# First two FFN segments: summing the weight-group partial down-projections on VectorE in SBUF, with renumbered evacuation and residual counts

A Trainium2 kernel in raw Bass, reviewed for correctness before it was run.

## The reference

~~~python
import numpy as np
import jax
import jax.numpy as jnp
def _softmax(x, axis=-1):
    return jax.nn.softmax(x, axis=axis)
def _gelu(x):
    return jax.nn.gelu(x, approximate=True)
def _silu(x):
    return jax.nn.silu(x)
def _sigmoid(x):
    return jax.nn.sigmoid(x)
def _layernorm(x, axis=-1, eps=1e-05):
    m = jnp.mean(x, axis=axis, keepdims=True)
    v = jnp.var(x, axis=axis, keepdims=True)
    return (x - m) / jnp.sqrt(v + eps)
def _scatter_add(tgt, idx, src, axis=0):
    return tgt.at[idx].add(src)
def _segment_sum(src, seg, n):
    return jax.ops.segment_sum(src, seg, n)
kernel_name = 'mk_macaron_d1_jaxref_r8_c6a4de'
def setup_inputs(seed: int=0):
    np.random.seed(seed)
    _w = jnp.asarray
    def _L0_attn_setup():
        import jax, jax.numpy as jnp
        import numpy as np
        EPS = 1e-05
        NUM_HEADS = 16
        def _linear_attention(x, Wq, Wk, Wv, Wo, bo):
            B, L, E = x.shape
            H = NUM_HEADS
            D = E // H
            q = (x @ Wq.T).reshape(B, L, H, D)
            k = (x @ Wk.T).reshape(B, L, H, D)
            v = (x @ Wv.T).reshape(B, L, H, D)
            phi_q = jax.nn.elu(q) + 1.0
            phi_k = jax.nn.elu(k) + 1.0
            pq = jnp.moveaxis(phi_q, 1, 0)
            pk = jnp.moveaxis(phi_k, 1, 0)
            vt = jnp.moveaxis(v, 1, 0)
            S0 = jnp.zeros((B, H, D, D), x.dtype)
            z0 = jnp.zeros((B, H, D), x.dtype)
            def step(carry, inp):
                S, z = carry
                pq_t, pk_t, v_t = inp
                S = S + pk_t[..., :, None] * v_t[..., None, :]
                z = z + pk_t
                num = jnp.einsum('bhd,bhde->bhe', pq_t, S)
                den = jnp.sum(pq_t * z, axis=-1, keepdims=True) + EPS
                return ((S, z), num / den)
            (_, _), out = jax.lax.scan(step, (S0, z0), (pq, pk, vt))
            out = jnp.moveaxis(out, 0, 1).reshape(B, L, E)
            return out @ Wo.T + bo
        key = jax.random.key(seed)
        ks = jax.random.split(key, 6)
        B, L, E = (4, 512, 128)
        s = 1.0 / np.sqrt(E)
        return {'x': jax.random.normal(ks[0], (B, L, E), jnp.float32), 'Wq': jax.random.normal(ks[1], (E, E), jnp.float32) * s, 'Wk': jax.random.normal(ks[2], (E, E), jnp.float32) * s, 'Wv': jax.random.normal(ks[3], (E, E), jnp.float32) * s, 'Wo': jax.random.normal(ks[4], (E, E), jnp.float32) * s, 'bo': jnp.zeros((E,), jnp.float32)}
    _L0_attn_in = _L0_attn_setup()
    def _L0_ffn_setup():
        import jax, jax.numpy as jnp
        import numpy as np
        NUM_EXPERTS = 8
        HIDDEN = 128
        FFN = 512
        BATCH = 2
        SEQ = 256
        key = jax.random.key(seed)
        k_x, k_g, k_u, k_d = jax.random.split(key, 4)
        scale_in = 1.0 / np.sqrt(HIDDEN)
        scale_mid = 1.0 / np.sqrt(FFN)
        return {'hidden_states': jax.random.normal(k_x, (BATCH, SEQ, HIDDEN), dtype=jnp.float32), 'Wg': jax.random.normal(k_g, (NUM_EXPERTS, HIDDEN, FFN), dtype=jnp.float32) * scale_in, 'Wu': jax.random.normal(k_u, (NUM_EXPERTS, HIDDEN, FFN), dtype=jnp.float32) * scale_in, 'Wd': jax.random.normal(k_d, (NUM_EXPERTS, FFN, HIDDEN), dtype=jnp.float32) * scale_mid}
    _L0_ffn_in = _L0_ffn_setup()
    _d = {'L0_attn_x': _L0_attn_in['x'], 'L0_attn_Wq': _L0_attn_in['Wq'], 'L0_attn_Wk': _L0_attn_in['Wk'], 'L0_attn_Wv': _L0_attn_in['Wv'], 'L0_attn_Wo': _L0_attn_in['Wo'], 'L0_attn_bo': _L0_attn_in['bo'], 'L0_ffn_Wg': _L0_ffn_in['Wg'], 'L0_ffn_Wu': _L0_ffn_in['Wu'], 'L0_ffn_Wd': _L0_ffn_in['Wd']}
    _x0 = _d['L0_attn_x']
    _d['L0_attn_x'] = jax.random.normal(jax.random.fold_in(jax.random.key(seed), 1), (8, 1024, 128), dtype=_x0.dtype)
    del _x0
    return _d
def reference(L0_attn_x, L0_attn_Wq, L0_attn_Wk, L0_attn_Wv, L0_attn_Wo, L0_attn_bo, L0_ffn_Wg, L0_ffn_Wu, L0_ffn_Wd):
    def _L0_attn_ref(x, Wq, Wk, Wv, Wo, bo):
        import jax, jax.numpy as jnp
        import numpy as np
        EPS = 1e-05
        NUM_HEADS = 16
        def _linear_attention(x, Wq, Wk, Wv, Wo, bo):
            B, L, E = x.shape
            H = NUM_HEADS
            D = E // H
            q = (x @ Wq.T).reshape(B, L, H, D)
            k = (x @ Wk.T).reshape(B, L, H, D)
            v = (x @ Wv.T).reshape(B, L, H, D)
            phi_q = jax.nn.elu(q) + 1.0
            phi_k = jax.nn.elu(k) + 1.0
            pq = jnp.moveaxis(phi_q, 1, 0)
            pk = jnp.moveaxis(phi_k, 1, 0)
            vt = jnp.moveaxis(v, 1, 0)
            S0 = jnp.zeros((B, H, D, D), x.dtype)
            z0 = jnp.zeros((B, H, D), x.dtype)
            def step(carry, inp):
                S, z = carry
                pq_t, pk_t, v_t = inp
                S = S + pk_t[..., :, None] * v_t[..., None, :]
                z = z + pk_t
                num = jnp.einsum('bhd,bhde->bhe', pq_t, S)
                den = jnp.sum(pq_t * z, axis=-1, keepdims=True) + EPS
                return ((S, z), num / den)
            (_, _), out = jax.lax.scan(step, (S0, z0), (pq, pk, vt))
            out = jnp.moveaxis(out, 0, 1).reshape(B, L, E)
            return out @ Wo.T + bo
        return _linear_attention(x, Wq, Wk, Wv, Wo, bo)
    def _L0_ffn_ref(hidden_states, Wg, Wu, Wd):
        import jax, jax.numpy as jnp
        import numpy as np
        NUM_EXPERTS = 8
        HIDDEN = 128
        FFN = 512
        BATCH = 2
        SEQ = 256
        B, S, H = hidden_states.shape
        x = hidden_states.reshape(-1, H)
        def expert_step(acc, w):
            wg, wu, wd = w
            h = jax.nn.silu(x @ wg) * (x @ wu)
            return (acc + h @ wd, None)
        acc, _ = jax.lax.scan(expert_step, jnp.zeros_like(x), (Wg, Wu, Wd))
        return acc.reshape(B, S, H)
    x = L0_attn_x
    x = x + 0.5 * _L0_ffn_ref(_layernorm(x, axis=-1), L0_ffn_Wg, L0_ffn_Wu, L0_ffn_Wd)
    x = x + _L0_attn_ref(_layernorm(x, axis=-1), L0_attn_Wq, L0_attn_Wk, L0_attn_Wv, L0_attn_Wo, L0_attn_bo)
    x = x + 0.5 * _L0_ffn_ref(_layernorm(x, axis=-1), L0_ffn_Wg, L0_ffn_Wu, L0_ffn_Wd)
    return x
_drawn_inputs = setup_inputs
def setup_inputs(seed=0):
    import zlib
    import numpy as np
    out = dict(_drawn_inputs(seed))
    spreads = {'L0_attn_bo': (0.0, 0.1)}
    factors = {'L0_attn_Wq': 4.188}
    for name, (base, spread) in spreads.items():
        noise = np.random.default_rng([zlib.crc32(name.encode()), seed]).standard_normal(out[name].shape)
        drawn = base * np.exp(spread * noise) if base else spread * noise
        out[name] = jnp.asarray(drawn.astype(out[name].dtype))
    for name, factor in factors.items():
        out[name] = (out[name] * factor).astype(out[name].dtype)
    return out
~~~

## The kernel before

This version passed the check below.

Parts that the change does not touch are left out, as marked.

~~~python
from collections import defaultdict
from contextlib import ExitStack
import concourse.bass as bass
from concourse import mybir
P = 128
F32 = mybir.dt.float32
F16 = mybir.dt.float16
BF16 = mybir.dt.bfloat16
I32 = mybir.dt.int32
ALU = mybir.AluOpType
ACT = mybir.ActivationFunctionType
AX = mybir.AxisListType
LN_EPS = 1e-5
ATT_EPS = 1e-5
HEADS = 16
W_EXP = 4
MIN_EXP = 40
H_EXP = 2 * (7 + W_EXP + 1) - 15
EXP_MASK = 0x7F800000
LAG = 4
ATT_STEP = 102
NORM_LEAD = 15
OWED = {-3: 1, -2: 2, -1: 3, 0: 4, 1: 1, 2: -1, 3: -1, 4: -1, 5: -1}
QUIET = range(-4, 1)
TURNED = 8
SPARE = 680
ROWS_FROM = 20
def macaron_program(nc, x_d, wq_d, wk_d, wv_d, wo_d, bo_d, wg_d, wu_d, wd_d, out_d):
    B, L, E = x_d.shape
    X, _, FF = wg_d.shape
    D = E // HEADS
    T = 512
    TT = T // P
    BB = L // T
    NB = B * BB
    SL = FF // P
    NC = X * SL
    NP = 4
    CUTS = (0, NC // NP, 2 * NC // NP, NC)
    NZ = len(CUTS) - 1
    assert E == P and BB == 2 and FF % P == 0 and L % T == 0 and X % NP == 0
    MAXIMA = [(-1, "w_diag", 1), (1, "w_scale", 1), (4, "w_max", (0, 1)), (5, "w_max", (1, 1)),
# ... lines 43 to 45 left out
    WARM = (22, 4, 9)
    SPREADS = [(1, 1), (10, 2), (25, 3)]
    LATE = {("g", 1): 0, ("u", 1): 1, ("d", 0): 2, ("d", 1): 6, ("g", 2): 12, ("u", 2): 13, ("g", 3): 14, ("u", 3): 15, ("d", 2): 17}
    VECTOR_LOW = {(w, x): SL * x + (16 if x >= 4 else 8) + v for w, v in (("g", -5), ("u", -4), ("d", 1)) for x in range(4 - (w == "d"), X)}
# ... lines 50 to 52 left out
    segs = [(f, b * BB + j) for f, b in order for j in range(BB)]
    seg_of = {fb: s for s, fb in enumerate(segs)}
    NS = len(segs)
    NU = NS * NC
    parts = [(s, CUTS[z], CUTS[z + 1]) for z in range(NZ) for s in range(2)] + [(s, 0, NC) for s in range(2, NS - 1)]
    parts += [(NS - 1, 0, ROWS_FROM), (NS - 1, ROWS_FROM, NC)]
    units = [(s, c) for s, c0, c1 in parts for c in range(c0, c1)]
    starts, ends_at, u = [], [], 0
    for s, c0, c1 in parts:
        starts.append(u)
        u += c1 - c0
        ends_at.append(u)
    seg_end = {s: u for (s, _, _), u in zip(parts, ends_at)}
    NE = len(parts)
    NF, N_ALL = seg_end[0], seg_end[1]
    assert B == 8 and len(seg_of) == 2 * NB
    pe_at, act_at, dve_at, pool_at, sp_at = (defaultdict(list) for _ in range(5))
    load, pair, held = defaultdict(int), {}, {}
    def room(t, n):
        share = {t: min(n, SPARE - load[t])}
        if share[t] < min(n, 192):
            return None
        while sum(share.values()) < n:
            t += 1
            share[t] = min(n - sum(share.values()), SPARE)
            if load[t] + share[t] > SPARE:
                return None
        return share
    def vector(t, kind, i, n, two=False):
# ... lines 82 to 93 left out
    def gpsimd(t, kind, i, units):
# ... lines 95 to 98 left out
        return t + units
    def take(t, kind, i, then=None):
        while t in held or t + 1 in held or (then and room(t + 1, T + 64) is None):
            t += 1
# ... lines 103 to 108 left out
    def layer_norm(t, i, of):
        t = vector(t, of + "stats", i, SPARE)
        t = vector(t, of + "aggr", i, SPARE // 2)
        pool_at[t].append((of + "rstd", i))
        t = max(t + 2, normed[of])
        for j in range(TT):
            act_at[t + j].append((of + "norm", TT * i + j))
        act_at[t + TT].append((of + "hi", i))
        t = gpsimd(t + TT + 1, of + "lo", i, 1)
        sp_at[t].append((of + "T", i))
        normed[of] = t
        return t + 1
    evacs = []
    def results(t, e):
        evacs.append((t - 1, "down", e))
        t = vector(t, "turn", e, T + 64)
        sp_at[t].append(("turn_out", e))
        pool_at[t + 3 if e > 3 else NF + 2 * e].append(("resid", e))
        return t + 6
    load.update({t: -(T + 64) for t in range(NF)})
    def first_use(x):
        return units.index((0, SL * x))
    for x in range(X):
        for w, lead in (("g", -6), ("u", -5), ("d", 0)):
            t = LATE.get((w, x), max(first_use(x) + lead, 0))
            if x or w == "d":
                act_at[t].append(("w" + w + "_hi", x))
                if (w, x) in VECTOR_LOW:
                    dve_at[VECTOR_LOW[w, x]].append(("w" + w + "_lo", x))
                    load[VECTOR_LOW[w, x]] += SPARE
                else:
                    pool_at[t].append(("w" + w + "_lo", x))
    for t, kind, i in MAXIMA:
        dve_at[t].append((kind, i))
        load[t] += SPARE
    for t, i in SPREADS:
        held[t - 1] = held[t] = ("spread", i)
        pe_at[t].append(("spread", i))
    def blocks_of(b):
        return range(b * BB, (b + 1) * BB)
    for s, (f, blk) in enumerate(segs):
        if s == 1:
            pe_at[1].append(("norm_T", 1))
            act_at[1].append(("xn_hi", 1))
            dve_at[1].append(("xn_lo", 1))
            load[1] += T + 64
            normed[""] = NF
            for e in range(2):
                results(ends_at[e] + LAG + 1, e)
            for e in range(2, 2 * NZ - 1):
                results(ends_at[e] + LAG + 1, e)
        elif s > 1:
            layer_norm(NC * s - NORM_LEAD, s, "")
        if 0 < s < NS - 1:
            t = results(seg_end[s] + LAG + 1, s + 2 * NZ - 2)
        elif s:
            results(ends_at[NE - 2] + LAG + 1, NE - 2)
            t = NU + LAG
            dve_at[t].append(("resid", 0))
        if f == 2:
            sp_at[t].append(("out", s + 2 * NZ - 2 + (s == NS - 1)))
    t = NF - 10
    for i in range(2):
        t = vector(t + 3, "watt_max", i, SPARE)
    for i in range(2):
        t = vector(t + 1, "watt_diag", i, SPARE)
    t = take(t + 1, "watt_spread", 0, "watt_scale")
# ... lines 176 to 264 left out
    FIRST, LAST = -1, NU + LAG + 8
# ... lines 266 to 284 left out
    with ExitStack() as ctx:
        def sb(name, shape, dt=F32):
            return ctx.enter_context(nc.sbuf_tensor(name, shape, dt))
# ... lines 288 to 292 left out
        NR = 3
# ... lines 294 to 307 left out
        NHF = 4
# ... lines 309 to 311 left out
        NH = 8
# ... lines 313 to 315 left out
        NX = 2
# ... lines 317 to 339 left out
        G, U, DN, Q, K, V, O = (0, 3, 6), (1, 4, 7), (2, 5, 8), 9, 10, 11, 12
# ... lines 341 to 348 left out
        psum = [ctx.enter_context(nc.psum_tensor(f"bank{i}", [P, T], F32)) for i in range(8)]
        NG, NUP = 3, 3
        gate_ps, up_ps, down_ps, misc_ps = psum[0:3], psum[3:6], psum[6], psum[7]
        rep_d = nc.dram_tensor("rep_scratch", (B, 2, P, L), F32, kind="Internal").ap()
        term_d = nc.dram_tensor("term_scratch", (B, D, P, P), F32, kind="Internal").ap()
        turn_d = nc.dram_tensor("turn_scratch", (NE + NB, T, E), F32, kind="Internal").ap()
        rden_d = nc.dram_tensor("rden_scratch", (B, HEADS, L), F32, kind="Internal").ap()
        sems = {}
        def sem(name):
            if name not in sems:
                sems[name] = ctx.enter_context(nc.semaphore(name))
# ... lines 360 to 370 left out
        def by_vector(w, x):
            return x == 0 and w != "d" or (w, x) in VECTOR_LOW
        def low_of(w, x):
            return sem(f"w{w}_lo" if by_vector(w, x) else f"w{w}_lo_pool")
        def low_count(w, x):
            return sum(by_vector(w, y) == by_vector(w, x) for y in range(x + 1))
        SPREAD = [(0, 2), (2, 1), (3, 3), (6, 3)]
# ... lines 378 to 381 left out
        def _(sp):
            def load_x(blk):
                sp.dma_start(x_block(blk), block_rows(x_rows, blk)).then_inc(sem(f"x_in{blk}"), 16)
            def turn_out(kind, i, to):
                sp.wait_ge(sem("turn"), evac[kind, i])
                for k in range(P // Q32):
                    sp.dma_start(turn_d[to, :, cols(k, Q32)].rearrange("(s p) n -> p s n", p=Q32),
# ... lines 389 to 411 left out
            for n in range(FIRST, LAST):
                for kind, i in sp_at[n]:
                    if kind == "T":
                        sp.wait_ge(sem("lo"), i - 1)
                        if i >= NX:
                            sp.wait_ge(sem("up"), seg_end[i - NX])
                        sp.dma_start_transpose(xn[:, i % NX, :, :].rearrange("p h (t q) -> p (h t) q", q=P),
                                               half_tok[:, i % 2, :, :].rearrange("p h n -> p (h n)")
# ... lines 420 to 464 left out
                        sp.dma_start(rden, src.to_broadcast([HEADS, D, L])).then_inc(sem("rden_load"), 16)
                    elif kind == "watt_turn":
                        sp.wait_ge(sem("watt_lo"), 4)
                        sp.dma_start_transpose(watt_turned[:, :, :], watt_half.rearrange("p h n -> p (h n)")
                                               ).then_inc(sem("watt_turned"), 16)
                    elif kind == "turn_out":
                        turn_out("down", i, i)
                    elif kind == "wo_turn_out":
                        turn_out("wo", i, NE + i)
                    elif kind == "out":
                        blk = segs[parts[i][0]][1]
                        if i < NE - 1:
                            sp.wait_ge(sem("resid"), 16 * (i + 1))
                            sp.dma_start(block_rows(out_rows, blk), x_block(blk)).then_inc(sem("out"), 16)
                        else:
                            for done, t in ((1, slice(0, 2)), (2, slice(2, 4))):
                                sp.wait_ge(sem("resid_last"), done)
                                sp.dma_start(block_rows(out_rows, blk)[:, t, :], x_block(blk)[:, t, :]).then_inc(sem("out"), 16)
            sp.wait_ge(sem("out"), 16 * (NB + 1))
        @block.tensor
        def _(pe):
            def take_turn(kind, i):
                before = turn[kind, i] - 1
                if before >= 0:
                    was, k = turns[before]
# ... lines 490 to 505 left out
            def gate_high(n):
# ... lines 507 to 510 left out
                elif c == 0:
                    pe.wait_ge(sem("lo_first"), 2) if s == 1 else pe.wait_ge(sem(f"xn_T{i}"), 16 * (s // NX))
                if s == 0 and c % SL == 0:
                    pe.wait_ge(sem("wg_hi"), c // SL + 1)
# ... lines 515 to 518 left out
            def gate_low(n):
                s, c = units[n]
                if s == 0 and c % SL == 0:
                    pe.wait_ge(low_of("g", c // SL), low_count("g", c // SL))
                pe.matmul(gate_ps[n % NG][:, :], wg_lo[:, cols(c, P)], xn_hi[:, s % NX, :], start=False, stop=True
                          ).then_inc(sem("gate"), 1)
            def up(n):
# ... lines 526 to 529 left out
                if n >= NF + NUP:
                    pe.wait_ge(sem("h_lo"), n - NUP - NF + 1)
                elif n >= NUP:
                    pe.wait_ge(sem("h"), n - NUP + 1)
                pe.matmul(bank[:, :], wu_hi[:, cols(c, P)], xn_hi[:, i, :], start=True, stop=False)
                pe.matmul(bank[:, :], wu_hi[:, cols(c, P)], xn_lo[:, i, :], start=False, stop=False)
                if s == 0 and c % SL == 0:
                    pe.wait_ge(low_of("u", c // SL), low_count("u", c // SL))
                pe.matmul(bank[:, :], wu_lo[:, cols(c, P)], xn_hi[:, i, :], start=False, stop=True).then_inc(sem("up"), 1)
            def down(n):
                s, c = units[n]
                i = n % NH
                pe.wait_ge(sem("h_lo"), n - NF + 1) if n >= NF else pe.wait_ge(sem("h_lo_first"), n + 1)
                if s == 0 and c % SL == 0:
                    pe.wait_ge(sem("wd_hi"), c // SL + 1)
                if n == 0:
                    pe.wait_ge(sem("lo_first"), 2)
                if n and n in starts:
                    pe.wait_ge(sem("down_evac"), starts.index(n))
                first, last = n in starts, n + 1 in ends_at
                if n >= starts[-1]:
                    if n == starts[-1]:
                        pe.wait_ge(sem("wo_evac"), NB)
                    for half in range(2):
                        made = down_rows(n, half)
                        if n == NU - 1:
                            made.then_inc(sem("down_rows"), 1)
                    if n < NU - 1:
                        made.then_inc(sem("down"), 1)
                    return
                pe.matmul(down_ps[:, :], wd_hi[:, cols(c, P)], h_hi[:, i, :], start=first, stop=False)
                pe.matmul(down_ps[:, :], wd_hi[:, cols(c, P)], h_lo[:, i, :], start=False, stop=False)
                if s == 0 and c % SL == 0:
                    pe.wait_ge(low_of("d", c // SL), low_count("d", c // SL))
                pe.matmul(down_ps[:, :], wd_lo[:, cols(c, P)], h_hi[:, i, :], start=False, stop=last
                          ).then_inc(sem("down"), 1)
            def down_rows(n, half):
                c, i = units[n][1], n % NH
# ... lines 568 to 633 left out
        def _(act):
            def norm(blk, t, k, out):
                act.activation(xn_tok[:, k // 2, cols(t, P)], x_tok[:, blk * TT + t, :], ACT.Identity,
                               bias=shift[:, k, t:t + 1], scale=rstd[:, k, t:t + 1]).then_inc(sem(out), 1)
            def weight_high(w, hi, raw, of, x):
                z = (x >= 2) + (x >= 4)
# ... lines 640 to 642 left out
                if not by_vector(w, x):
                    act.activation(raw[:, cols(x, FF)], raw[:, cols(x, FF)], ACT.Copy, scale=scale[of[z]]
                                   ).then_inc(sem(f"w{w}_scaled"), 1)
            def silu(n):
                act.wait_ge(sem("gate"), n + 1)
                if n >= 3:
                    act.wait_ge(sem("h"), n - 2)
                act.activation(silu_sb[:, n % 3, :], gate_ps[n % NG][:, :], ACT.Silu, scale=unscale[G[group(n)]]
                               ).then_inc(sem("silu"), 1)
            def high(n):
                act.wait_ge(sem("h"), n + 1)
                if n >= NH:
                    act.wait_ge(sem("down"), n - NH + 1)
                act.activation(h_hi[:, n % NH, :], up_ps[n % NUP][:, :] if n >= NF else h_sb(n), ACT.Copy).then_inc(sem("h_hi"), 1)
            def down_evac(e):
                act.wait_ge(sem("down"), ends_at[e])
                if e:
                    act.wait_ge(sem("turn"), evac["down", e] - 1)
                act.wait_ge(sem("out_scale"), min(e // 2, NZ) + 1)
                act.activation(down_sb[:, :], down_ps[:, :], ACT.Copy, scale=out_scale[min(e // 2, NZ)]).then_inc(sem("down_evac"), 1)
            act.wait_ge(sem("pool_half"), 1)
            act.activation(warm[:, :], minus_half[:, :], ACT.Silu)
            act.wait_ge(sem("shift"), 1)
            for t in range(TT):
                norm(0, t, 0, "norm")
            act.wait_ge(sem("norm_T"), 1)
            act.activation(xn_hi[:, 0, :], down_ps[:, :], ACT.Copy).then_inc(sem("xn_hi"), 1)
            weight_high("g", wg_hi, raw_g, G, 0)
            weight_high("u", wu_hi, raw_u, U, 0)
            for n in range(FIRST, LAST):
                if n - LAG in ends_at[:-1]:
                    down_evac(ends_at.index(n - LAG))
                if 0 <= n < NU:
                    silu(n)
                if 0 <= n - 1 < NU:
                    high(n - 1)
                for kind, i in act_at[n]:
                    if kind == "wg_hi":
                        weight_high("g", wg_hi, raw_g, G, i)
                    elif kind == "wu_hi":
                        weight_high("u", wu_hi, raw_u, U, i)
                    elif kind == "wd_hi":
                        weight_high("d", wd_hi, raw_d, DN, i)
                    elif kind == "norm":
                        k, t = divmod(i, TT)
                        if t == 0:
                            act.wait_ge(sem("shift"), k + 1)
                            act.wait_ge(sem("lo"), k - 2) if k > 2 else act.wait_ge(sem("norm_T"), k)
                        norm(segs[k][1], t, k % 2, "norm")
                    elif kind == "xn_hi":
                        act.wait_ge(sem("norm_T"), i + 1)
                        act.activation(xn_hi[:, i, :], down_ps[:, :], ACT.Copy).then_inc(sem("xn_hi"), 1)
                    elif kind == "hi":
                        act.wait_ge(sem("norm"), TT * i)
                        if i >= 4:
                            act.wait_ge(sem(f"xn_T{i % NX}"), 16 * ((i - 2) // NX))
                        act.activation(half_tok[:, i % 2, 0, :], xn_tok[:, 0, :], ACT.Copy).then_inc(sem("hi"), 1)
                    elif kind == "att_norm":
                        a, t = divmod(i, TT)
# ... lines 702 to 706 left out
                    elif kind == "att_hi":
                        act.wait_ge(sem("att_norm"), TT * (i + 1))
                        if i >= BB:
                            act.wait_ge(sem(f"xa_T{i % BB}"), 16 * (i // BB))
                        act.activation(half_tok[:, 2 + i % 2, 0, :], xn_tok[:, 1, :], ACT.Copy).then_inc(sem("att_hi"), 1)
                    elif kind == "k_evac":
                        b, j = divmod(i, BB)
# ... lines 714 to 718 left out
                        act.activation(ka[:, cols(j)], misc_ps[:, :], ACT.Copy, scale=unscale[K])
                        act.activation(kl[:, cols(j)], misc_ps[:, :], ACT.Relu, scale=unscale[K]).then_inc(sem("k_evac"), 1)
                    elif kind == "q_evac":
                        b, j = divmod(i, BB)
# ... lines 723 to 726 left out
                        act.activation(qa[:, cols(j)], misc_ps[:, :], ACT.Copy, scale=unscale[Q])
                        act.activation(ql[:, cols(j)], misc_ps[:, :], ACT.Relu, scale=unscale[Q]).then_inc(sem("q_evac"), 1)
                    elif kind == "v_evac":
                        b, j = divmod(i, BB)
                        act.wait_ge(sem("proj_v"), i + 1)
                        if b > 1:
                            act.wait_ge(sem("k_v"), BB * D * (b - 1))
                        act.activation(v_T[:, cols(b % 2 * BB + j)], misc_ps[:, :], ACT.Copy).then_inc(sem("v_evac"), 1)
                    elif kind == "out_hi":
                        act.wait_ge(sem("att_out"), BB * (i // BB + 1))
                        j = cols(i % BB)
                        act.activation(out_hi[:, j], num[:, j], ACT.Copy).then_inc(sem("out_hi"), 1)
                    elif kind == "wo_evac":
                        act.wait_ge(sem("wo"), i + 1)
                        act.wait_ge(sem("turn"), evac["wo", i] - 1)
                        if i == 0:
                            act.wait_ge(sem("bo_in"), 16)
# ... lines 744 to 759 left out
        def _(dve):
# ... lines 761 to 787 left out
            def take_scale(k, m, out):
                made = dve.tensor_reduce(cells(1, k, m), misc_ps[:, 0:m * P].rearrange("p (m q) -> p m q", q=P), AX.X, ALU.max)
                made.then_inc(sem("scale_step"), 1)
                chain["scale"] += 1
                dve.wait_ge(sem("scale_step"), chain["scale"])
                for j in range(k, k + m):
                    made = dve.tensor_scalar(unscale[j], amax_all[j], 2.0 ** -MIN_EXP, 2.0 ** -W_EXP, ALU.max, ALU.mult)
                made.then_inc(sem("scale_step"), 1)
                chain["scale"] += 1
                dve.wait_ge(sem("scale_step"), chain["scale"])
                dve.reciprocal(cells(3, k, m), cells(4, k, m)).then_inc(sem(out), 1)
            def weight_scale(i):
# ... lines 800 to 806 left out
            def group_out(z):
                dve.wait_ge(sem("w_scale"), 2 + z)
                dve.wait_ge(sem("h_first"), z + 1)
                dve.tensor_scalar(out_scale[z], gu_unscale[z], unscale[DN[z]], None, ALU.mult).then_inc(sem("out_scale"), 1)
            def weight_low(w, hi, lo, raw, of, x):
                dve.wait_ge(sem(f"w{w}_hi"), x + 1)
                dve.scalar_tensor_tensor(lo[:, cols(x, FF)], raw[:, cols(x, FF)], scale[of[(x >= 2) + (x >= 4)]], hi[:, cols(x, FF)],
                                         ALU.mult, ALU.subtract).then_inc(low_of(w, x), 1)
            def h(n):
                dve.wait_ge(sem("silu"), n + 1)
                dve.wait_ge(sem("up"), n + 1)
                if n in starts[0:2 * NZ:2]:
                    dve.wait_ge(sem("h_first"), group(n) + 1)
                elif n == N_ALL:
                    dve.wait_ge(sem("h_scales"), 1)
                if NHF <= n < NF:
                    dve.wait_ge(sem("h_lo_first"), n - NHF + 1)
                dve.scalar_tensor_tensor(up_ps[n % NUP][:, :] if n >= NF else h_sb(n), silu_sb[:, n % 3, :],
                                         (h_scale if n >= N_ALL else h_first)[group(n)],
                                         up_ps[n % NUP][:, :],
                                         ALU.mult, ALU.mult).then_inc(sem("h"), 1)
            def low(n):
                dve.wait_ge(sem("h_hi"), n + 1)
                dve.tensor_tensor(h_lo[:, n % NH, :], up_ps[n % NUP][:, :], h_hi[:, n % NH, :], ALU.subtract
                                  ).then_inc(sem("h_lo"), 1)
            def turn_squares(kind, i):
                if evac[kind, i] > 1:
                    dve.wait_ge(sem("turn_out"), 16 * (P // Q32) * (evac[kind, i] - 1))
                dve.transpose(turn_sb[:, :], down_sb[:, :]).then_inc(sem("turn"), 1)
            chain = {"scale": 0}
            dve.wait_ge(sem("x_in0"), 16)
            norm_stats(0, 0, "stats")
            norm_aggr(0, "stats", 1, "mean_var")
            for w in range(2):
                piece_max(w, 0, amax_row[w])
            dve.wait_ge(sem("pool_const"), 1)
            diagonal(0)
            dve.wait_ge(sem("x_in1"), 16)
            norm_stats(1, 1, "stats")
            norm_aggr(1, "stats", 2, "mean_var")
            dve.wait_ge(sem("xn_hi"), 1)
            dve.tensor_tensor(xn_lo[:, 0, :], down_ps[:, :], xn_hi[:, 0, :], ALU.subtract).then_inc(sem("lo_first"), 1)
            weight_scale(0)
            group_scales(0)
            weight_low("g", wg_hi, wg_lo, raw_g, G, 0)
            weight_low("u", wu_hi, wu_lo, raw_u, U, 0)
            piece_max(2, 0, amax_row[DN[0]])
            for n in range(FIRST, LAST):
                if 0 <= n < NU:
                    h(n)
                if NF <= n - 1 < NU:
                    low(n - 1)
                for kind, i in dve_at[n]:
                    if kind == "w_max":
                        w, j = i
                        piece_max(w, j, amax_row[3 + w] if j == 1 else amax_part[:, w, j - 2:j - 1])
                    elif kind == "wg_lo":
                        weight_low("g", wg_hi, wg_lo, raw_g, G, i)
                    elif kind == "wu_lo":
                        weight_low("u", wu_hi, wu_lo, raw_u, U, i)
                    elif kind == "wd_lo":
                        weight_low("d", wd_hi, wd_lo, raw_d, DN, i)
                    elif kind == "w_diag":
# ... lines 870 to 875 left out
                    elif kind == "h_scales":
                        dve.wait_ge(sem("out_scale"), NZ)
                        dve.tensor_reduce(out_scale[NZ], scal[:, 74:74 + NZ], AX.X, ALU.max).then_inc(sem("out_scale"), 1)
                        dve.wait_ge(sem("out_scale"), NZ + 1)
                        dve.reciprocal(out_rec, out_scale[NZ]).then_inc(sem("out_rec"), 1)
                        dve.wait_ge(sem("out_rec"), 1)
                        for z in range(NZ):
                            made = dve.tensor_scalar(h_scale[z], out_scale[z], out_rec, h_first[z], ALU.mult, ALU.mult)
                        made.then_inc(sem("h_scales"), 1)
                    elif kind == "xn_lo":
                        dve.wait_ge(sem("xn_hi"), i + 1)
                        dve.tensor_tensor(xn_lo[:, i, :], down_ps[:, :], xn_hi[:, i, :], ALU.subtract
                                          ).then_inc(sem("lo_first"), 1)
                    elif kind == "stats":
                        f, blk = segs[i]
                        if f == 1:
                            dve.wait_ge(sem(f"x_in{blk}"), 16)
                        else:
                            dve.wait_ge(sem("att_resid"), 16 * (blk + 1))
                        norm_stats(blk, i % 2, "stats")
                    elif kind == "aggr":
                        norm_aggr(i % 2, "stats", i + 1, "mean_var")
                    elif kind == "turn":
                        dve.wait_ge(sem("down_evac"), i + 1)
                        turn_squares("down", i)
                    elif kind == "wo_turn":
                        dve.wait_ge(sem("wo_evac"), i + 1)
                        turn_squares("wo", i)
                    elif kind == "resid":
                        dve.wait_ge(sem("resid"), 16 * (NE - 1))
                        for half in range(2):
                            j = cols(half, T // 2)
                            x = x_flat(segs[-1][1])[:, j]
                            dve.wait_ge(sem("down_rows"), half + 1)
                            dve.scalar_tensor_tensor(x, (misc_ps, down_ps)[half][:, j], out_scale[NZ], x, ALU.mult, ALU.add
                                                     ).then_inc(sem("resid_last"), 1)
                    elif kind == "att_stats":
                        dve.wait_ge(sem("resid"), 16 * (seg_of[1, i] + 2 * NZ - 1))
                        norm_stats(i, 2 + i % 2, "att_stats")
                    elif kind == "att_aggr":
                        norm_aggr(2 + i % 2, "att_stats", i + 1, "att_mean_var")
                    elif kind == "phi_k":
                        dve.wait_ge(sem("exp_k"), i // BB + 1)
                        j = i % BB
                        dve.scalar_tensor_tensor(ka[:, cols(j)], ka[:, cols(j)], 1.0, kl[:, cols(j)], ALU.min, ALU.add
                                                 ).then_inc(sem("phi_k"), 1)
                    elif kind == "phi_q":
                        dve.wait_ge(sem("exp_q"), i // BB + 1)
                        j = i % BB
                        dve.scalar_tensor_tensor(qa[:, cols(j)], qa[:, cols(j)], 1.0, ql[:, cols(j)], ALU.min, ALU.add
                                                 ).then_inc(sem("phi_q"), 1)
                    elif kind == "z_scan":
# ... lines 928 to 943 left out
                    elif kind == "den":
# ... lines 945 to 948 left out
                        dve.tensor_reduce(den_all[:, cols(half, P // 2)], rden.rearrange("p (d t) -> p t d", d=D)[:, cols(half, P // 2), :],
                                          AX.X, ALU.add).then_inc(sem("den"), 1)
                    elif kind == "recip":
                        b, half = divmod(i, 2)
# ... lines 953 to 969 left out
                    elif kind == "watt_scale":
                        dve.wait_ge(sem("watt_spread"), 1)
                        take_scale(Q, 4, "watt_scale")
                        dve.wait_ge(sem("watt_scale"), 1)
                        dve.tensor_tensor(out_unscale, unscale[V], unscale[O], ALU.mult).then_inc(sem("out_unscale"), 1)
                    elif kind == "watt_lo":
                        dve.wait_ge(sem("watt_hi"), i + 1)
                        dve.scalar_tensor_tensor(watt_half[:, 4 + i, :], watt_raw[i][:, :], scale[Q + i], watt_half[:, i, :],
                                                 ALU.mult, ALU.subtract).then_inc(sem("watt_lo"), 1)
        @block.gpsimd
        def _(pool):
            def row_scale(k, of, i):
                pool.wait_ge(sem(of + "mean_var"), i + 1)
                pool.tensor_scalar(var_eps[:, k, :], mean_var[:, k, :, 1], LN_EPS, None, ALU.add).then_inc(sem("pool_step"), 1)
                pool.tensor_scalar(shift[:, k, :], mean_var[:, k, :, 0], -1.0, None, ALU.mult)
                chain["step"] += 1
# ... lines 986 to 988 left out
                pool.wait_ge(sem("pool_step"), chain["step"])
                pool.tensor_tensor(shift[:, k, :], shift[:, k, :], rstd[:, k, :], ALU.mult).then_inc(sem(of + "shift"), 1)
            chain = {"step": 0}
            def weight_low(w, hi, lo, raw, x):
                pool.wait_ge(sem(f"w{w}_scaled"), low_count(w, x))
                pool.tensor_tensor(lo[:, cols(x, FF)], raw[:, cols(x, FF)], hi[:, cols(x, FF)], ALU.subtract
                                   ).then_inc(low_of(w, x), 1)
            def low(n):
                pool.wait_ge(sem("h_hi"), n + 1)
                if n >= NH:
                    pool.wait_ge(sem("down"), n - NH + 1)
                pool.tensor_tensor(h_lo[:, n % NH, :], h_sb(n), h_hi[:, n % NH, :], ALU.subtract).then_inc(sem("h_lo_first"), 1)
            pool.memset(ident[:, :], 0.0).then_inc(sem("pool_zero"), 1)
# ... lines 1002 to 1013 left out
            for t in range(TT):
                made = pool.tensor_scalar(xn_tok[:, 0, cols(t, P)], x_tok[:, TT + t, :], rstd[:, 1, t:t + 1],
                                          shift[:, 1, t:t + 1], ALU.mult, ALU.add)
            made.then_inc(sem("norm_second"), 1)
            for n in range(FIRST, LAST):
                if 0 <= n - 1 < NF:
                    low(n - 1)
                for kind, i in pool_at[n]:
                    if kind == "wg_lo":
                        weight_low("g", wg_hi, wg_lo, raw_g, i)
                    elif kind == "wu_lo":
                        weight_low("u", wu_hi, wu_lo, raw_u, i)
                    elif kind == "wd_lo":
                        weight_low("d", wd_hi, wd_lo, raw_d, i)
                    elif kind == "resid":
                        blk = segs[parts[i][0]][1]
                        pool.wait_ge(sem("turn_out"), 16 * (P // Q32) * evac["down", i])
                        if i:
                            pool.wait_ge(sem("resid"), 16 * i)
                        pool.dma_start(x_block(blk), turn_d[i, :, :].rearrange("(t p) e -> p t e", p=P), accum_op=ALU.add
                                       ).then_inc(sem("resid"), 16)
                    elif kind == "rstd":
                        row_scale(i % 2, "", i)
                    elif kind == "att_rstd":
                        row_scale(2 + i % 2, "att_", i)
                    elif kind == "lo":
                        pool.wait_ge(sem("hi"), i - 1)
                        pool.tensor_tensor(half_tok[:, i % 2, 1, :], xn_tok[:, 0, :], half_tok[:, i % 2, 0, :], ALU.subtract
                                           ).then_inc(sem("lo"), 1)
                    elif kind == "att_lo":
                        pool.wait_ge(sem("att_hi"), i + 1)
                        pool.tensor_tensor(half_tok[:, 2 + i % 2, 1, :], xn_tok[:, 1, :], half_tok[:, 2 + i % 2, 0, :],
                                           ALU.subtract).then_inc(sem("att_lo"), 1)
                    elif kind == "att_resid":
                        pool.wait_ge(sem("turn_out"), 16 * (P // Q32) * evac["wo", i])
                        if i:
                            pool.wait_ge(sem("att_resid"), 16 * i)
# ... lines 1051 to 1057 left out
                    elif kind == "q_z":
                        j = i % BB
                        pool.wait_ge(sem("z_scan"), i + 1)
                        pool.wait_ge(sem("phi_q"), i + 1)
                        pool.tensor_tensor(ql[:, cols(j)], qa[:, cols(j)], kl[:, cols(j)], ALU.mult).then_inc(sem("q_z"), 1)
                    elif kind == "k_v":
                        b, d = divmod(i, D)
# ... lines 1065 to 1070 left out
                        for j in range(BB):
                            pool.tensor_tensor(ring("kv", i)[:, cols(j)], ring("k_rep", i)[:, cols(j)],
                                               v_T[:, cols(b % 2 * BB + j)],
                                               ALU.mult).then_inc(sem("k_v"), 1)
                    elif kind == "q_state":
                        b, d = divmod(i, D)
# ... lines 1077 to 1090 left out
                    elif kind == "num_add":
                        if i % D > 1:
                            pool.wait_ge(sem("num_add"), added(i - 1))
                        pool.wait_ge(sem("q_state"), BB * (i + 1))
                        pool.dma_start(num, ring("kv", i), accum_op=ALU.add).then_inc(sem("num_add"), 16)
_INS = ['L0_attn_x', 'L0_attn_Wq', 'L0_attn_Wk', 'L0_attn_Wv', 'L0_attn_Wo', 'L0_attn_bo',
        'L0_ffn_Wg', 'L0_ffn_Wu', 'L0_ffn_Wd']
def kernel(**inputs):
# ... lines 1099 to 1104 left out
    for name in _INS:
        a = _np.ascontiguousarray(inputs[name])
        arrays[f"in_{name}"] = a
        args.append(nc.dram_tensor(f"in_{name}", a.shape, _mybir.dt.from_np(a.dtype), kind="ExternalInput").ap())
    shape = inputs['L0_attn_x'].shape
    out = nc.dram_tensor("out_0", shape, _mybir.dt.float32, kind="ExternalOutput").ap()
# ... lines 1111 to 1114 left out
~~~

## The change

The first two segments split their down-projection into three weight groups. Each group's partial result was scaled out of PSUM by ScalarE, transposed, sent to DRAM and added to `x` by its own accumulating DMA. The new version keeps a running scaled sum per segment on VectorE, stored in the columns of `raw_g` and `raw_u` that expert 0 no longer needs. Only the complete sum goes to `down_sb` and through the turn and residual path. That removes four turns, four DRAM round trips and four accumulating DMAs, and the semaphore counts are shifted by `R0` to match.

~~~diff
--- before.py
+++ after.py
@@ -63,8 +63,9 @@
         u += c1 - c0
         ends_at.append(u)
     seg_end = {s: u for (s, _, _), u in zip(parts, ends_at)}
     NE = len(parts)
+    R0 = 2 * NZ - 2
     NF, N_ALL = seg_end[0], seg_end[1]
     assert B == 8 and len(seg_of) == 2 * NB
     pe_at, act_at, dve_at, pool_at, sp_at = (defaultdict(list) for _ in range(5))
     load, pair, held = defaultdict(int), {}, {}
@@ -122,9 +123,9 @@
     def results(t, e):
         evacs.append((t - 1, "down", e))
         t = vector(t, "turn", e, T + 64)
         sp_at[t].append(("turn_out", e))
-        pool_at[t + 3 if e > 3 else NF + 2 * e].append(("resid", e))
+        pool_at[t + 3].append(("resid", e))
         return t + 6
     load.update({t: -(T + 64) for t in range(NF)})
     def first_use(x):
         return units.index((0, SL * x))
@@ -137,8 +138,10 @@
                     dve_at[VECTOR_LOW[w, x]].append(("w" + w + "_lo", x))
                     load[VECTOR_LOW[w, x]] += SPARE
                 else:
                     pool_at[t].append(("w" + w + "_lo", x))
+    for end in ends_at[:2 * NZ]:
+        load[end + LAG - 1] += T + 64
     for t, kind, i in MAXIMA:
         dve_at[t].append((kind, i))
         load[t] += SPARE
     for t, i in SPREADS:
@@ -152,16 +155,13 @@
             act_at[1].append(("xn_hi", 1))
             dve_at[1].append(("xn_lo", 1))
             load[1] += T + 64
             normed[""] = NF
-            for e in range(2):
-                results(ends_at[e] + LAG + 1, e)
-            for e in range(2, 2 * NZ - 1):
-                results(ends_at[e] + LAG + 1, e)
+            results(ends_at[R0] + LAG + 1, R0)
         elif s > 1:
             layer_norm(NC * s - NORM_LEAD, s, "")
         if 0 < s < NS - 1:
-            t = results(seg_end[s] + LAG + 1, s + 2 * NZ - 2)
+            t = results(seg_end[s] + LAG + 1, s + R0)
         elif s:
             results(ends_at[NE - 2] + LAG + 1, NE - 2)
             t = NU + LAG
             dve_at[t].append(("resid", 0))
@@ -473,9 +473,9 @@
                         turn_out("wo", i, NE + i)
                     elif kind == "out":
                         blk = segs[parts[i][0]][1]
                         if i < NE - 1:
-                            sp.wait_ge(sem("resid"), 16 * (i + 1))
+                            sp.wait_ge(sem("resid"), 16 * (i - R0 + 1))
                             sp.dma_start(block_rows(out_rows, blk), x_block(blk)).then_inc(sem("out"), 16)
                         else:
                             for done, t in ((1, slice(0, 2)), (2, slice(2, 4))):
                                 sp.wait_ge(sem("resid_last"), done)
@@ -544,9 +544,10 @@
                     pe.wait_ge(sem("wd_hi"), c // SL + 1)
                 if n == 0:
                     pe.wait_ge(sem("lo_first"), 2)
                 if n and n in starts:
-                    pe.wait_ge(sem("down_evac"), starts.index(n))
+                    k = starts.index(n)
+                    pe.wait_ge(sem("down_add"), k) if k <= 2 * NZ else pe.wait_ge(sem("down_evac"), k - 2 * NZ)
                 first, last = n in starts, n + 1 in ends_at
                 if n >= starts[-1]:
                     if n == starts[-1]:
                         pe.wait_ge(sem("wo_evac"), NB)
@@ -655,12 +656,11 @@
                     act.wait_ge(sem("down"), n - NH + 1)
                 act.activation(h_hi[:, n % NH, :], up_ps[n % NUP][:, :] if n >= NF else h_sb(n), ACT.Copy).then_inc(sem("h_hi"), 1)
             def down_evac(e):
                 act.wait_ge(sem("down"), ends_at[e])
-                if e:
-                    act.wait_ge(sem("turn"), evac["down", e] - 1)
-                act.wait_ge(sem("out_scale"), min(e // 2, NZ) + 1)
-                act.activation(down_sb[:, :], down_ps[:, :], ACT.Copy, scale=out_scale[min(e // 2, NZ)]).then_inc(sem("down_evac"), 1)
+                act.wait_ge(sem("turn"), evac["down", e] - 1)
+                act.wait_ge(sem("out_scale"), NZ + 1)
+                act.activation(down_sb[:, :], down_ps[:, :], ACT.Copy, scale=out_scale[NZ]).then_inc(sem("down_evac"), 1)
             act.wait_ge(sem("pool_half"), 1)
             act.activation(warm[:, :], minus_half[:, :], ACT.Silu)
             act.wait_ge(sem("shift"), 1)
             for t in range(TT):
@@ -669,9 +669,9 @@
             act.activation(xn_hi[:, 0, :], down_ps[:, :], ACT.Copy).then_inc(sem("xn_hi"), 1)
             weight_high("g", wg_hi, raw_g, G, 0)
             weight_high("u", wu_hi, raw_u, U, 0)
             for n in range(FIRST, LAST):
-                if n - LAG in ends_at[:-1]:
+                if n - LAG in ends_at[2 * NZ:-1]:
                     down_evac(ends_at.index(n - LAG))
                 if 0 <= n < NU:
                     silu(n)
                 if 0 <= n - 1 < NU:
@@ -828,8 +828,23 @@
             def low(n):
                 dve.wait_ge(sem("h_hi"), n + 1)
                 dve.tensor_tensor(h_lo[:, n % NH, :], up_ps[n % NUP][:, :], h_hi[:, n % NH, :], ALU.subtract
                                   ).then_inc(sem("h_lo"), 1)
+            def down_add(e):
+                z, s = divmod(e, 2)
+                total = (raw_g, raw_u)[s][:, 0:T]
+                dve.wait_ge(sem("down"), ends_at[e])
+                dve.wait_ge(sem("out_scale"), z + 1)
+                if z == 0:
+                    dve.wait_ge(low_of("g", 0), 1)
+                    dve.wait_ge(low_of("u", 0), 1)
+                    dve.tensor_scalar(total, down_ps[:, :], out_scale[z], None, ALU.mult).then_inc(sem("down_add"), 1)
+                    return
+                dve.wait_ge(sem("down_add"), e - 1)
+                if e > R0:
+                    dve.wait_ge(sem("turn"), 1)
+                dve.scalar_tensor_tensor(down_sb[:, :] if e >= R0 else total, down_ps[:, :], out_scale[z], total,
+                                         ALU.mult, ALU.add).then_inc(sem("down_add"), 1)
             def turn_squares(kind, i):
                 if evac[kind, i] > 1:
                     dve.wait_ge(sem("turn_out"), 16 * (P // Q32) * (evac[kind, i] - 1))
                 dve.transpose(turn_sb[:, :], down_sb[:, :]).then_inc(sem("turn"), 1)
@@ -853,8 +868,10 @@
             piece_max(2, 0, amax_row[DN[0]])
             for n in range(FIRST, LAST):
                 if 0 <= n < NU:
                     h(n)
+                if n - LAG + 1 in ends_at[:2 * NZ]:
+                    down_add(ends_at.index(n - LAG + 1))
                 if NF <= n - 1 < NU:
                     low(n - 1)
                 for kind, i in dve_at[n]:
                     if kind == "w_max":
@@ -895,23 +912,23 @@
                         norm_stats(blk, i % 2, "stats")
                     elif kind == "aggr":
                         norm_aggr(i % 2, "stats", i + 1, "mean_var")
                     elif kind == "turn":
-                        dve.wait_ge(sem("down_evac"), i + 1)
+                        dve.wait_ge(sem("down_add"), i + 1) if i < 2 * NZ else dve.wait_ge(sem("down_evac"), i - 2 * NZ + 1)
                         turn_squares("down", i)
                     elif kind == "wo_turn":
                         dve.wait_ge(sem("wo_evac"), i + 1)
                         turn_squares("wo", i)
                     elif kind == "resid":
-                        dve.wait_ge(sem("resid"), 16 * (NE - 1))
+                        dve.wait_ge(sem("resid"), 16 * (NE - 1 - R0))
                         for half in range(2):
                             j = cols(half, T // 2)
                             x = x_flat(segs[-1][1])[:, j]
                             dve.wait_ge(sem("down_rows"), half + 1)
                             dve.scalar_tensor_tensor(x, (misc_ps, down_ps)[half][:, j], out_scale[NZ], x, ALU.mult, ALU.add
                                                      ).then_inc(sem("resid_last"), 1)
                     elif kind == "att_stats":
-                        dve.wait_ge(sem("resid"), 16 * (seg_of[1, i] + 2 * NZ - 1))
+                        dve.wait_ge(sem("resid"), 16 * (seg_of[1, i] + 1))
                         norm_stats(i, 2 + i % 2, "att_stats")
                     elif kind == "att_aggr":
                         norm_aggr(2 + i % 2, "att_stats", i + 1, "att_mean_var")
                     elif kind == "phi_k":
@@ -1027,10 +1044,10 @@
                         weight_low("d", wd_hi, wd_lo, raw_d, i)
                     elif kind == "resid":
                         blk = segs[parts[i][0]][1]
                         pool.wait_ge(sem("turn_out"), 16 * (P // Q32) * evac["down", i])
-                        if i:
-                            pool.wait_ge(sem("resid"), 16 * i)
+                        if i > R0:
+                            pool.wait_ge(sem("resid"), 16 * (i - R0))
                         pool.dma_start(x_block(blk), turn_d[i, :, :].rearrange("(t p) e -> p t e", p=P), accum_op=ALU.add
                                        ).then_inc(sem("resid"), 16)
                     elif kind == "rstd":
                         row_scale(i % 2, "", i)
~~~

## The check

The check is the build for the chip, then a run in the instruction-level simulator with its race detector on. The run must end, and the outputs must be finite and agree with the reference within bounds. The ways it can end:

A. it passes
B. a data race: two accesses to the same memory (SBUF, PSUM or DRAM) that nothing orders, a PSUM bank conflict among them
C. a semaphore race: a wait that different increments can meet, or an increment or clear that is not ordered with a wait and can change what the wait sees
D. deadlock or hang: instructions wait on each other for ever, whether the build finds the cycle, the simulator stops, or the run times out
E. NaN or inf turns up in an output or on the way
F. wrong values: finite, but they differ from the reference by more than the check allows
G. a read of memory that was never written or still holds another tile's data, or an access out of bounds
H. the build refuses the kernel: no space, an operand or instruction that the hardware rules do not allow, or a check of the builder such as low-precision accumulation
I. the chip stops the program with an error

## The review, before the run

Constants: NC = 32, CUTS = (0, 8, 16, 32), NZ = 3 and NE = 37. `ends_at` begins 8, 16, 24, 32, 48, 64, 96. NF = 48, N_ALL = 64, R0 = 4.

**Deadlock on VectorE (least trusted).** The evacuation wait moves from ScalarE into VectorE's own stream, so everything `down_add` waits for must not sit later in that stream.
- `down_add` runs at steps 11, 19, 27, 35, 51 and 67, after `h(n)` and before `low(n-1)`.
- It waits for `down` of unit end-1. With LAG = 4, TensorE should issue that at step end+3.
- From NF on, that unit needs `low(end-1)`, which VectorE did at step end. Before NF it needs GpSimd's `h_lo_first`.
- TensorE's `up(end+3)` needs `low(end)` and even `up(end+4)` needs only `low(end+1)`; both are done. A cycle needs TensorE two units ahead, which `FIRST = -1` argues against.
- VectorE's own `wd_lo` for experts 3 to 7 falls at steps 21, 33, 37, 41 and 45. The matching downs come at steps 24, 37, 40, 44 and 48, ahead of the adds at 27 and 51.
- `out_scale` z+1 comes from `group_out(z)`, tied to `w_scale` 2+z. Spreads at 1, 10 and 25 put these well before 11, 27 and 51. The exact calls are out of view.
- `dve.wait_ge(sem("turn"), 1)` at step 67 needs turn 4 earlier in the stream. It is placed from step 53, before layer norm and attention claim slots.

**`down_ps`.** TensorE's next part waits `down_add` k for k = 1..6, and there are six adds. Part 7 waits `down_evac` 1, which is e = 6. Part 36 waits 30, and `ends_at[2 * NZ:-1]` gives e = 6..35, which is 30. No other engine touches the bank between, so there is no bank conflict.

**`raw_g[:, 0:T]` and `raw_u[:, 0:T]`.** FF = T = 512, so this is exactly expert 0.
- Its readers are `piece_max` 0, ScalarE's `weight_high` and VectorE's `weight_low`.
- `weight_low` waits for `wg_hi` or `wu_hi`, and `down_add` waits `low_of("g", 0)` and `low_of("u", 0)`. Both are VectorE semaphores, and count 1 is x = 0.
- ScalarE's in-place scaling skips these columns because `by_vector` is true there. Later pieces use other columns.
- If attention buffers alias this storage, their data comes from `att_stats`, scheduled after step 67 in VectorE's stream.

**Running total.** e = 2..5 wait `down_add` >= e-1, so the add two places back has completed. The Trainium skill's VectorE page says program order alone does not protect a same-engine read after write; these waits do. The z = 0 form overwrites, so old weights never enter the sum.

**`down_sb`.** e = 4 is its first writer. e = 5 waits for turn 1. e = 6 on ScalarE waits `evac["down", e] - 1`. The turn waits `down_add` 5 or 6, later `down_evac` i-5. No `wo` result can precede e = 5, because batch 0 needs both segments.

**Residual counts.** e = 4..35 gives 32 DMAs. The final wait is 16 * (37 - 1 - 4) = 16 * 32. Segment s is e = s + 4, so `att_stats` waits s + 1 and `out` waits i - R0 + 1. GpSimd chains i - R0. All agree. `turn_out` counts follow `evac`, rebuilt from a list holding only scheduled results.

**Scheduling.** The extra load at steps 51 and 67 may push `watt_diag` or `watt_spread` back a few steps. They chain through returned times and are needed only once the attention projections start.

**Operands.** `scalar_tensor_tensor` has one PSUM input, one SBUF input and a [P,1] scalar, all starting at partition 0. The Trainium skill's PSUM page allows one PSUM tensor input per VectorE instruction. The output is fp32 in SBUF and no new space is allocated.

**Numerics.** `out_scale[z]` matches each group for e = 2z + s. e >= 6 uses `out_scale[NZ]`, as before. Only the order of fp32 additions changes.

Remaining doubt: a hidden consumer of the old `resid` or `down_evac` numbering, hidden aliasing, or TensorE's unseen step order.

A 0.82, B 0.05, C 0.02, D 0.05, E 0.01, F 0.02, G 0.01, H 0.015, I 0.005

Forecast: A

## The result

The version passed the check. It also gave the right result on a Trainium2 chip.

## Which parts matter

Each of these was run through the same check:

- the change without its part at lines 477 to 548 (from `sp.wait_ge(sem("resid"), 16 * (i + 1))`) of the kernel before: deadlocked ("DeadlockException: Deadlock detected! / simulate(): machine quiescent with 40 timeline(s) still parked — deadlock: /   core 0 I-1193: parked on DeviceAcquire { device: Engine { engine: PE, component: WAIT_STAGE }, role: OTHER, parts: DeviceParts { mask: 65535, mode: 0 } }")
- the change without its part at lines 905 to 1032 (from `dve.wait_ge(sem("resid"), 16 * (NE - 1))`) of the kernel before: deadlocked ("DeadlockException: Deadlock detected! / simulate(): machine quiescent with 21 timeline(s) still parked — deadlock: /   core 0 I-14301: parked on SemWait { wait: SyncWait { sync_type: semaphore, id: 183, ant_name: Some("h"), wait_mode: sem_ge_imm, wait_value: Some(62), wait_reg: None }, receive_overhead_ns: 4 }")

## Why

**Down bank `down_ps`.** TensorE may overwrite the bank only after the previous group's sum has been read. The order is `pe.wait_ge(sem("down_add"), k) if k <= 2 * NZ else pe.wait_ge(sem("down_evac"), k - 2 * NZ)`. `starts` begins 0, 8, 16, 24, 32, 48, 64, 96. Units 8 to 64 take k = 1..6 against six adds, and unit 96 takes `down_evac` 1, which is e = 6.

The first left-out run restores the old wait there, together with SP's old `out` count. In code order, TensorE waits at unit 8 for `down_evac` 1. ScalarE's first `down_evac` stands at step 100, because `n - LAG` must equal 96, and it needs `down` 96. ScalarE's earlier `silu` steps also need gates that TensorE cannot issue. TensorE waits for ScalarE and ScalarE for TensorE. The run deadlocked with an instruction parked on the PE `WAIT_STAGE`, which fits. SP's old count alone was not run; it would ask for 16 * 35 at i = 34, while only 16 * 32 ever arrive.

**Residual counts.** The accumulating DMAs are now e = 4..35, which is 32 of them. GpSimd waits `16 * (i - R0)` for i > 4, `att_stats` waits `16 * (seg_of[1, i] + 1)`, and the last `resid` waits `16 * (NE - 1 - R0)`, which is 512.

The second left-out run restores the old numbers. GpSimd's first `resid` has i = 4 and would wait for 64 before issuing the first DMA that could raise the semaphore, so the count stays at 0. The tool shows a wait for `h` to reach 62. In the printed code ScalarE first meets that value in `high(61)`, at step 62. It had passed `high(60)`, so VectorE had finished `h(60)` but not `h(61)`. That fits VectorE parked in `att_stats`, where the old wait is 16 * 5 = 80 for segment 0. The slot of `att_stats` is not printed, so this last step is an inference.

**VectorE waiting inside its own stream.** `down_add` for a part that ends at `end` sits at step end + 3 and needs `down` of unit end - 1. From NF on, that unit needs `low(end-1)`, which VectorE runs at step end. Expert 3's `wd_lo` stands at step 21, before the add at 27. The last `wd_lo` stands at 45, before the add at 51. The add at 27 put ahead of the `wd_lo` at 21, or the add at 51 put ahead of the one at 45, would make VectorE wait for itself; neither was run.

**Running totals.** `raw_g[:, 0:T]` and `raw_u[:, 0:T]` are expert 0's columns, since FF = T = 512. Each segment's first add waits `low_of("g", 0)` and `low_of("u", 0)`, and it overwrites instead of adding. Later adds wait `dve.wait_ge(sem("down_add"), e - 1)`, which covers the add two places back, on the same buffer.

**`down_sb`.** e = 4 writes it first. e = 5 waits `turn` 1. ScalarE at e = 6 waits `evac["down", e] - 1`. The turn waits `down_add` i + 1 for i < 6. Dropping any one of these was not run.

**Not settled.** The passing run covers the left-out lines as a whole: any aliasing of the raw buffers, the exact slots, and TensorE's order within a step. It does not show which of the untested waits are strictly needed.

## On a chip

The chip run gave the right result, which is the direct evidence. The Trainium skill's VectorE page reports stale same-engine reads on trn2 between two consecutive Vector instructions with no semaphore between them. In this code the `down_add` waits in front of the adds e = 2..5 and of the turns for e = 4 and 5 order the same-engine reads of the running totals and `down_sb` after the adds that write them.

## The review in hindsight

The forecast was right. Two steps decided it: listing what each `down_add` waits for against VectorE's own stream, and counting TensorE's k = 1..6 against six adds and the residuals as 16 * 32. Both left-out runs deadlock when counts of those kinds go back to the old numbers.

One step has a real flaw. For possible aliasing of the raw buffers the review said the attention data "comes from `att_stats`, scheduled after step 67 in VectorE's stream". Nothing printed gives that slot. `results` for e = 4 starts at step 53 and returns what `vector` gave it plus 6. The second left-out run points to VectorE stopping after `h(60)` and before finishing `h(61)`, which fits a first `att_stats` near step 60, ahead of the add at 67. The safety of any such aliasing was therefore not closed by that argument; the passing run with the race detector is the evidence for it.

## What to carry to other kernels

When early producers of a counted semaphore are removed, recount every waiter on every engine, including the producer's own chain. Here old counts left on TensorE and SP, or on VectorE and GpSimd, deadlocked the kernel. When a wait moves into another engine's in-order stream, list everything it depends on and check that none of it stands later in that stream. Do not rest an argument on a schedule slot that the code at hand does not give.
